# Two-layer graph attention over degree-sorted neighbours with layer normalisation

A Trainium2 kernel in Tile, and a series of changes to it. Each change is traced through the code, then its result is given.

Rows are ranked by degree and handled in tiles of 128, each with `SLOTS[t]` neighbour columns whose table rows are gathered into `ring` chunks of `CHUNK` = 2 slots. In layer 0, VectorE takes the dot products in `dots`, adds the mask `neg` and runs a softmax whose exponential is on ScalarE; ScalarE then builds diagonal matrices from the weights. TensorE sums the gathered rows through those matrices into two PSUM tiles per part, in 64 by 64 array tiles. A unit may be split into two parts, whose sums are brought together in `whole` before projection and normalisation. Generators and the `events` heap filled by `due` set the order in which the code issues this work, and Tile adds the semaphores and hands out the slots.

## The inputs

The reference program's inputs, by name, type and shape:

~~~text
x: float32 [8, 2048, 256]
adj: int32 [2048, 2048]
L0_gnn_W1: float32 [256, 256]
L0_gnn_W2: float32 [256, 256]
L0_gnn_W3: float32 [256, 256]
L1_gnn_W: float32 [256, 256]
L1_gnn_a: float32 [128]
~~~

## The kernel

This version passes the check below. Parts that the changes do not touch are left out, as marked.

~~~python
import math
from collections import deque
from contextlib import ExitStack
from functools import partial
from heapq import heappop, heappush
import concourse.bass as bass
import concourse.tile as tile
from concourse import mybir
from concourse.bass import ts
from concourse.masks import make_identity
from concourse._compat import with_exitstack
F32 = mybir.dt.float32
BF16 = mybir.dt.bfloat16
I32 = mybir.dt.int32
I16 = mybir.dt.int16
I8 = mybir.dt.int8
AF = mybir.ActivationFunctionType
ALU = mybir.AluOpType
AX = mybir.AxisListType
PSUM = bass.MemoryType.PSUM
AT = bass.IndirectOffsetOnAxis
P = 128
ALPHA = 0.2
EPS = 1e-5
H = 4
D = 64
MASKED = -127.0
DOWN = 2.0**-60
UP = 2.0**60
LOWEST = -3.0e38
SLOTS = (36, 23, 22, 20, 20, 19, 18, 17, 17, 16, 16, 15, 14, 14, 13, 11)
MAIN = 26
EXTRA = SLOTS[0] - MAIN
CHUNK = 2
RING = 16
MORE = 3
SPLIT = 16
LATE = 6
SLACK = (9, 4)
AHEAD = 2
SHARE = 5
FAR = float(2**16)
class Weights:
    def __init__(self, nc, const, tmp, ps_tile, w1, w2, w3, wq, a, C, tag, homes=None):
        KC = C // P
        self.ident = const.tile([P, P], F32, tag="ident", name=f"{tag}ident")
        make_identity(nc, self.ident)
        self.mhalf = const.tile([P, 1], F32, tag="mhalf", name=f"{tag}mhalf")
        nc.gpsimd.memset(self.mhalf, -0.5)
        self.roots = const.tile([P, 2], F32, tag="roots", name=f"{tag}roots")
        nc.gpsimd.memset(self.roots[:, 0:1], EPS)
        nc.gpsimd.memset(self.roots[:, 1:2], -math.log(2.0) / 3.0)
        if homes is None:
            homes = [const.tile([P, KC, C], F32, tag=n, name=f"{tag}{n}_sb") for n in ("A", "w3")]
        self.A, self.w3 = homes
        self.sqs = const.tile([P, KC, C + 3 * H], F32, tag="wqs", name=f"{tag}wqs")
        self.wqs = self.sqs[:, :, H:]
        a_bc = const.tile([P, 2 * D], F32, tag="a_bc", name=f"{tag}a_bc")
        w12 = tmp.tile([P, 2, KC, C], F32, tag="t", name=f"{tag}w12")
# ... lines 60 to 65 left out
    def products(self):
        nc, tmp, ps_tile, C, tag = self.of
        w12, a_bc = self.given
        KC = C // P
        wT = tmp.tile([P, 2, KC, C], F32, tag="t", name=f"{tag}wT")
# ... lines 71 to 90 left out
        for k in range(KC):
            for j in range(2):
                prod = tmp.tile([P, H, D], F32, tag="t", name=f"{tag}wa_{k}_{j}")
# ... lines 94 to 103 left out
    def rows_of(self, nc, const, j, C):
        self.wd = const.tile([P, C // P, P], F32, tag="wd", name="wd")
        nc.gpsimd.memset(self.wd, 0.0)
        for k in range(C // P):
            nc.vector.tensor_copy(
                self.wd[:, k, :].rearrange("p (h r) -> p h r", h=H)[:, :, 0],
                self.wqs[:, k, C + (1 - j) * H : C + (2 - j) * H],
            )
# ... lines 112 to 124 left out
):
    nc = tc.nc
    B, N, C = x.shape
    NT = N // P
    KC = C // P
    HB = B // 2
    HC = HB * C
    MOST = 2 + MAIN // 2 + EXTRA
    HG = HB * H
    HW = HC // 2
    CD = C + H
    QW = 2 * CD
    offs = [sum(SLOTS[:t]) for t in range(NT)]
    total = sum(SLOTS)
    const = ctx.enter_context(tc.tile_pool(name="const", bufs=1))
    ring = ctx.enter_context(tc.tile_pool(name="ring", bufs=RING + MORE))
    xrp = ctx.enter_context(tc.tile_pool(name="xres", bufs=4))
    wp = ctx.enter_context(tc.tile_pool(name="wide", bufs=4))
    ep = ctx.enter_context(tc.tile_pool(name="e", bufs=3))
    dp = ctx.enter_context(tc.tile_pool(name="diag", bufs=4))
    sp = ctx.enter_context(tc.tile_pool(name="small", bufs=4))
    ps = ctx.enter_context(tc.tile_pool(name="ps", bufs=4, space=PSUM))
    psa = ctx.enter_context(tc.tile_pool(name="psa", bufs=4, space=PSUM))
    def ps_tile(name):
        return ps.tile([P, 512], F32, tag="ps", name=name)
    def acc_tile(name):
        return psa.tile([P, 512], F32, tag="acc", name=name)
    def ring_tile(name):
        return ring.tile([P, CHUNK * 2 * QW], F32, tag="ring", name=name)
    def wide_tile(name):
        return wp.tile([P, 2 * QW], F32, tag="t", name=name)
    def gather(dst, table, index):
        nc.gpsimd.indirect_dma_start(
            out=dst, out_offset=None, in_=table, in_offset=AT(ap=index, axis=0),
            bounds_check=table.shape[0] - 1, oob_is_err=False,
        )
    def scatter(group, table, index, src):
        nc.gpsimd.engine_nop()
        ins = nc.gpsimd.indirect_dma_start(
            out=table, out_offset=AT(ap=index, axis=0), in_=src, in_offset=None
        )
        tc.declare_no_dep(ins.ins, group=group, reason="no row is written twice")
        tc.add_to_no_dep_group(group, ins.ins)
    xg = [tc.dram_tile([N, HC], F32, name=f"xg_{h}") for h in range(2)]
    edges = tc.dram_tile([N, N], I16, name="edges")
    x1s = [tc.dram_tile([N, HC], F32, name=f"x1s_{h}") for h in range(2)]
    qg = [tc.dram_tile([N, 2 * QW], F32, name=f"qg_{h}") for h in range(2)]
    own_d = [tc.dram_tile([N, HG], F32, name=f"own_{h}") for h in range(2)]
# ... lines 173 to 175 left out
    setup.__enter__()
    held = [ring_tile(f"held_{i}") for i in range(MORE)]
    kept = held[2][:, : 2 * KC * C].rearrange("p (i k c) -> p i k c", i=2, k=KC)
    q_rows = held[2][:, 2 * KC * C :][:, : 2 * (QW + 2 * H)].rearrange("p (r w) -> p r w", r=2)
    w = Weights(nc, const, wp, ps_tile, w1, w2, w3, wq, a, C, "", (kept[:, 0], kept[:, 1]))
    ident = w.ident
    g_rows = held[0][:, : 2 * HC].rearrange("p (i c) -> p i c", i=2)
    xo_rows, hs_rows = held[1][:, :HC], held[1][:, HC : 2 * HC]
    twice = const.tile([P, 64], F32, tag="twice", name="twice")
    nc.vector.tensor_tensor(twice, ident[:, :64], ident[:, 64:], ALU.add)
    adjs = []
    for it in range(NT):
        r = ring_tile(f"adj_{it}")
        nc.sync.dma_start(r[:, :N].bitcast(I32), adj[ts(it, P), :])
        adjs.append(r)
    count = xrp.tile([P, N], I16, tag="xr", name="count")
    nc.gpsimd.iota(count, pattern=[[1, N]], base=1, channel_multiplier=0)
    ids = const.tile([P, NT], F32, tag="ids", name="ids")
    nc.gpsimd.iota(
        ids, pattern=[[P, NT]], base=0, channel_multiplier=1, allow_small_or_imprecise_dtypes=True
    )
    meta = g_rows[:, 0, : NT * 8].rearrange("p (t n) -> p t n", n=8)
    nc.gpsimd.memset(meta, 0.0)
    one = const.tile([P, 1], F32, tag="one", name="one")
    nc.gpsimd.memset(one, 1.0)
    ones = const.tile([P, P], F32, tag="ones", name="ones")
    nc.gpsimd.memset(ones, 1.0)
    deg = const.tile([P, NT], F32, tag="deg", name="deg")
    junk = hs_rows.bitcast(BF16)[:, :N]
    def numbered(r):
        v = r.bitcast(I16)[:, :N]
        nc.vector.scalar_tensor_tensor(v, r[:, :N].bitcast(I32), 0.0, count, ALU.is_gt, ALU.mult)
        return v
    for it in range(NT):
        v = numbered(adjs[it])
        nc.gpsimd.memset(adjs[it][:, N // 2 :], 0.0)
        nc.scalar.activation(junk, v, AF.Sign, accum_out=deg[:, it : it + 1])
        nc.sync.dma_start(edges[ts(it, P), :], v)
# ... lines 214 to 216 left out
    key = const.tile([P, NT], F32, tag="key", name="key")
    nc.vector.scalar_tensor_tensor(key, deg, float(N), ids, ALU.mult, ALU.subtract)
    nkey = const.tile([P, NT], F32, tag="nkey", name="nkey")
# ... lines 220 to 222 left out
    for c in range(NT // 4):
        nc.vector.tensor_tensor(
            spread[:, ts(c, 512)].rearrange("p (t n) -> p t n", t=4),
            ident.unsqueeze(1).to_broadcast([P, 4, P]),
            key[:, ts(c, 4)].unsqueeze(2).to_broadcast([P, 4, P]),
            ALU.mult,
        )
        pk = ps_tile(f"ps_key_{c}")
        nc.tensor.matmul(pk, lhsT=ones, rhs=spread[:, ts(c, 512)], start=True, stop=True)
        nc.scalar.copy(keys[:, ts(c, 512)], pk)
    rank = const.tile([P, NT], F32, tag="rank", name="rank")
    ranki = const.tile([P, NT], I32, tag="ranki", name="ranki")
    sign = const.tile([P, NT // 2], F32, tag="sign", name="sign")
# ... lines 236 to 258 left out
    ranked = const.tile([P, 2, NT], F32, tag="ranked", name="ranked")
# ... lines 260 to 265 left out
    order = const.tile([P, NT], I32, tag="order", name="order")
    nc.vector.tensor_copy(order, ranked[:, 0, :])
    degs = ranked[:, 1, :]
    orderR = const.tile([P, NT, 2], I32, tag="orderR", name="orderR")
    orderP = const.tile([P, NT, 2], I32, tag="orderP", name="orderP")
    half = const.tile([P, NT, 2], F32, tag="half", name="half")
    oidx = const.tile([P, 2, 2, NT, 2], I32, tag="oidx", name="oidx")
    idx = const.tile([P, total], I32, tag="idx", name="idx")
    neg = const.tile([P, total], F32, tag="neg", name="neg")
# ... lines 275 to 294 left out
    def checks():
# ... lines 296 to 312 left out
        most = const.tile([P, 1], F32, tag="most", name="most")
# ... lines 314 to 323 left out
    def root(mv, name):
        _, var = mv
        z = sp.tile([P, HB], F32, tag="z", name=f"z_{name}", bufs=2)
        nc.scalar.activation(z, var, AF.Ln, bias=w.roots[:, 0:1], scale=1.0 / C)
        nc.scalar.activation(z, z, AF.Exp, bias=w.roots[:, 1:2], scale=-0.5)
        return z
    def factors(mv, z, name):
        mean, var = mv
        rstd = sp.tile([P, HB], F32, tag="rstd", name=f"rstd_{name}")
        nc.vector.scalar_tensor_tensor(rstd, z, 1.0 / C, z, ALU.mult, ALU.mult)
        nc.vector.scalar_tensor_tensor(rstd, var, EPS * C, rstd, ALU.add, ALU.mult)
        nc.vector.scalar_tensor_tensor(
            rstd, rstd, 3.0 * 2.0 ** (-2.0 / 3.0), z, ALU.subtract, ALU.mult, reverse0=True
        )
        nmr = sp.tile([P, HB], F32, tag="nmr", name=f"nmr_{name}")
        nc.vector.scalar_tensor_tensor(nmr, mean, -1.0, rstd, ALU.mult, ALU.mult)
        return rstd, nmr
    def normalise(dst, y, b, rstd, nmr):
        nc.scalar.activation(
            dst[:, b, :], y[:, b, :], AF.Identity,
            bias=nmr[:, b : b + 1], scale=rstd[:, b : b + 1],
        )
    def due(distance, stage, *args):
        heappush(events, (clock[0] + distance, len(stamps), partial(stage, *args)))
        stamps.append(None)
    def turn(src, name, dst):
        for i in range(2):
            pt = ps_tile(f"ps_t_{name}_{i}")
            for j in range(4):
                nc.tensor.transpose(pt[:, ts(j, P)], src[:, ts(4 * i + j, P)], ident)
            due(2, nc.scalar.copy, dst[:, ts(i, 512)], pt)
# ... lines 355 to 367 left out
    class Part:
        def __init__(self, at, K, extra):
            self.at, self.K, self.extra = at, K, extra
            self.main = K - extra
            self.wide = self.main + (EXTRA if extra else 0)
            self.plan = [[at + self.main]] if extra else []
            for k in range(0, self.main, CHUNK):
                self.plan.append([at + i for i in range(k, min(k + CHUNK, self.main))])
        def where(self, k):
            c, i = divmod(k, CHUNK)
            return c + self.extra, i
# ... lines 379 to 408 left out
    def chunk_job(u, i, c):
        cols = u.parts[i].plan[c]
        n = len(cols)
        r = ring_tile(f"s_{u.name}_{i}_{c}")
        table = (xg, qg)[u.layer][u.h]
        rows = r[:, : CHUNK * table.shape[1]].rearrange("p (s w) -> p s w", s=CHUNK)
        for i_, k in enumerate(cols):
            o = offs[u.t] + k
            gather(rows[:, i_, :], table[:, :], idx[:, o : o + 1])
        u.chunks[i].append((rows, n, clock[0]))
    def pump():
        while jobs and credits[0] > 0 and jobs[0][0]():
            credits[0] -= 1
            jobs.popleft()[1]()
    listed = [False] * NT
    loaded = {}
    def list_job(t):
        r = ring_tile(f"nb_{t}")
        if t in up[:3]:
            gather(r[:, :N].bitcast(I32), adj, order[:, t : t + 1])
        else:
            gather(r.bitcast(I16)[:, :N], edges[:, :], order[:, t : t + 1])
        loaded[t] = r
    def neighbours(t):
# ... lines 433 to 443 left out
        some = sp.tile([P, 128], F32, tag="some", name=f"some_{t}", bufs=1)[:, : 8 * blocks]
# ... lines 445 to 450 left out
        m = sp.tile([P, 40], F32, tag="m", name=f"m_{t}", bufs=2)
# ... lines 452 to 457 left out
        far = sp.tile([P, 40], F32, tag="far", name=f"far_{t}", bufs=2)[:, :K]
# ... lines 459 to 466 left out
    place = const.tile([P, EXTRA], F32, tag="place", name="place")
    bad = const.tile([P, NT + 4], F32, tag="bad", name="bad")
    numbered_extras = [False]
    def pause(n):
        at = clock[0] + n
        while clock[0] < at:
            yield
    def extras(m, o):
# ... lines 475 to 477 left out
        F, G = F[:, : EXTRA + 2], G[:, : EXTRA + 2]
# ... lines 479 to 499 left out
        pt = ps_tile("ps_extras")
        nc.tensor.transpose(pt[:, :P], one_of, ident)
        nc.tensor.matmul(pt[:, P : P + EXTRA + 2], lhsT=one_of, rhs=F, start=True, stop=True)
        yield from pause(2)
        nc.vector.tensor_copy(of_one, pt[:, :P])
        nc.vector.tensor_copy(G, pt[:, P : P + EXTRA + 2])
        nc.vector.tensor_tensor(end, p, G[:, 0:1], ALU.subtract)
        nc.vector.tensor_scalar(place, row[:, :EXTRA], end, None, ALU.is_equal)
        nc.vector.tensor_scalar(place, place, G[:, 1:2], None, ALU.mult)
        nc.vector.tensor_tensor(F[:, 2:], G[:, 2:], place, ALU.mult)
# ... lines 510 to 513 left out
        )
        numbered_extras[0] = True
    def own_rows(u):
        u.xo = xo_rows
        gather(u.xo, xg[u.h][:, :], order[:, u.t : u.t + 1])
    def before0(u):
# ... lines 520 to 522 left out
        u.xr = xrp.tile([P, 2, HW], F32, tag="xr", name=f"xr_{u.name}")
        for r in range(2):
            for c in range(2):
                nc.sync.dma_start(
                    u.xr[64 * c : 64 * c + 64, r, :], xo[64 * r : 64 * r + 64, ts(c, HW)]
                )
        for _ in range(4):
            yield
        xT = wide_tile(f"xT_{u.name}")
        turn(xo, f"x_{u.name}", xT)
        u.turned = True
        for _ in range(4):
            yield
# ... lines 536 to 538 left out
        project(
            xT, w.A, f"g_{u.name}", 2, lambda i, pp: nc.scalar.copy(u.g[:, ts(i, 512)], pp)
        )
        for _ in range(5):
            yield
        u.ready = True
    def dots(u, rows, others, into):
        for b in range(HB):
            jt = sp.tile([P, C], BF16, tag="j", name=f"j_{u.name}_{clock[0]}_{b}", bufs=4)
            nc.vector.tensor_tensor_reduce(
                out=jt,
                in0=rows[:, ts(b, C)],
                in1=others(b),
                scale=1.0,
                scalar=0.0,
                op0=ALU.mult,
                op1=ALU.add,
                accum_out=into(b),
            )
    def logits0(u):
        while not u.ready:
            yield 0
        for i, part in enumerate(u.parts):
            n, o = f"{u.name}_{i}", offs[u.t] + part.at
            K = part.wide
            if i == 0:
                both = ep.tile([P, 2, HB, MOST], F32, tag="e", name=f"e_{n}")
# ... lines 566 to 568 left out
            for k in range(part.main):
                if i == 0 and k == part.main - 4 and u.parts[-1].extra:
                    due(0, spread_g, u)
                c, s = part.where(k)
                while len(u.chunks[i]) <= c:
                    yield 0
                while clock[0] < u.chunks[i][c][2] + 3:
                    yield 0
                dots(
                    u,
                    u.chunks[i][c][0][:, s, :],
                    lambda b: u.g[:, ts(b, C)],
                    lambda b, k=k: e[:, b, 1 + k : 2 + k],
                )
                yield 1
            while part.extra and not u.placed:
                yield 0
            p = e[:, :, 1 : 1 + K]
            nc.vector.scalar_tensor_tensor(p, p, ALPHA, p, ALU.mult, ALU.max)
            nc.vector.tensor_tensor(
                p, p, neg[:, o : o + K].unsqueeze(1).to_broadcast([P, HB, K]), ALU.add
            )
            v = p
            if i:
                v = e[:, :, : 1 + K]
                nc.vector.tensor_copy(e[:, :, 0], u.m[0])
            m = sp.tile([P, HG], F32, tag="m1", name=f"m_{n}")[:, :HB]
            u.m.append(m)
            nc.vector.tensor_reduce(m, v, AX.X, ALU.max)
            nc.vector.tensor_tensor(
                v, v, m.unsqueeze(2).to_broadcast([P, HB, v.shape[2]]), ALU.subtract
            )
            due(2, nc.scalar.activation, v, v, AF.Exp)
            due(4, weights0, u, i, K, e, m)
            yield 0
    def spread_g(u):
        u.gx = [ps_tile(f"ps_gx_{u.name}_{i}") for i in range(2)]
        for i in range(2):
            nc.tensor.matmul(
                u.gx[i], lhsT=one_of, rhs=u.g[:, ts(i, 512)], start=True, stop=True
            )
    def extra_logits0(u, i, e):
        main = u.parts[i].main
        while not u.chunks[i] or u.gx is None:
            yield 0
        while clock[0] < u.chunks[i][0][2] + 3:
            yield 0
        b = wide_tile(f"xe_{u.name}")
        x, ex = b[:, :HB], b[:, 16 : 16 + HB * EXTRA]
        ex = ex.rearrange("p (b k) -> p b k", b=HB)
        dots(
            u,
            u.chunks[i][0][0][:, 0, :],
            lambda b: u.gx[b // 2][:, ts(b % 2, C)],
            lambda b: x[:, b : b + 1],
        )
        nc.vector.tensor_tensor(
            ex,
            x.unsqueeze(2).to_broadcast([P, HB, EXTRA]),
            place.unsqueeze(1).to_broadcast([P, HB, EXTRA]),
            ALU.mult,
        )
        def to_rows():
            pe = ps_tile(f"ps_xe_{u.name}")[:, : HB * EXTRA]
            nc.tensor.matmul(
                pe, lhsT=of_one, rhs=b[:, 16 : 16 + HB * EXTRA], start=True, stop=True
            )
            due(2, into_place, pe)
        def into_place(pe):
            nc.vector.tensor_copy(
                e[:, :, 1 + main : 1 + main + EXTRA], pe.rearrange("p (b k) -> p b k", b=HB)
            )
            u.placed = True
        due(1, to_rows)
        yield 1
    def weights0(u, i, K, e, m):
        p = v = e[:, :, 1 : 1 + K]
        sm = sp.tile([P, HG], F32, tag="s1", name=f"s_{u.name}_{i}")[:, :HB]
# ... lines 647 to 649 left out
        nc.vector.tensor_reduce(sm, v, AX.X, ALU.add)
        if i == len(u.parts) - 1:
            nc.vector.reciprocal(sm, sm)
            v = e[:, :, : 1 + K] if i else p
            nc.vector.tensor_tensor(
                v, v, sm.unsqueeze(2).to_broadcast([P, HB, v.shape[2]]), ALU.mult
            )
            if i:
                due(2, spread_shares, u, e[:, :, 0])
            if u.parts[i].extra:
                due(2, extra_weights0, u, p[:, :, K - EXTRA :])
        u.s.append(sm)
        u.p[i] = p
    def extra_weights0(u, p):
        pw = ps_tile(f"ps_xw_{u.name}")[:, : HB * EXTRA].rearrange("p (b k) -> p b k", b=HB)
        nc.tensor.matmul(pw, lhsT=one_of, rhs=p, start=True, stop=True)
        def select():
            b = wide_tile(f"xw_{u.name}")
            x, wx = b[:, 16 : 16 + HB * EXTRA].rearrange("p (b k) -> p b k", b=HB), b[:, :HB]
            nc.vector.tensor_tensor(
                x, pw, place.unsqueeze(1).to_broadcast([P, HB, EXTRA]), ALU.mult
            )
            nc.vector.tensor_reduce(wx, x, AX.X, ALU.add)
            u.wx = wx
        due(2, select)
    def spread_shares(u, f):
        G = 2 if u.layer == 0 else HG // 2
        fs = sp.tile([P, 2, G], F32, tag=f"f{u.layer}", name=f"f_{u.name}", bufs=2 - u.layer)
        for r in range(2):
            rr = slice(64 * r, 64 * r + 64)
            pf = ps_tile(f"ps_f_{u.name}_{r}")[:, :G]
            for c in range(2):
                nc.tensor.matmul(
                    pf[64 * c : 64 * c + 64],
                    lhsT=ident[rr, rr],
                    rhs=f[rr, ts(c, G)],
                    start=True,
                    stop=True,
                    tile_position=(64 * r, 64 * c),
                )
            due(2, nc.scalar.copy, fs[:, r, :], pf)
        u.fs = fs
    def add_slot(acc, k, K, rows, diag):
        for j in range(1 if diag is None else 2):
            for c in range(2):
                for r in range(2):
                    rr = slice(64 * r, 64 * r + 64)
                    if diag is None:
                        out, lhsT = acc[r][64 * c : 64 * c + 64, :], ident[rr, rr]
                        rhs = rows[rr, ts(c, 2 * CD)].rearrange("p (j w) -> p j w", j=2)[:, :, :C]
                    else:
                        out, lhsT = acc[r][64 * c : 64 * c + 64, ts(j, C)], diag[rr, 2 * c + j, :]
                        rhs = rows[rr, ts(2 * c + j, C)]
                    nc.tensor.matmul(
                        out,
                        lhsT=lhsT,
                        rhs=rhs,
                        start=(k == 0 and j == 0),
                        stop=(k == K - 1 and (j == 1 or diag is None)),
                        tile_position=(64 * r, 64 * c),
                    )
    def add_extra(acc, rows, lhsT, width):
        for r in range(2):
            for j in range(2 * C // width):
                for c in range(2):
                    rhs = rows[:, ts(2 * c + j, C)]
                    if width > C:
                        rhs = rows[:, ts(c, 2 * CD)].rearrange("p (j w) -> p j w", j=2)[:, :, :C]
                    nc.tensor.matmul(
                        acc[r][64 * c : 64 * c + 64, ts(j, width)],
                        lhsT=lhsT(r, c, j),
                        rhs=rhs,
                        start=False,
                        stop=(j == 2 * C // width - 1),
                        tile_position=(0, 64 * c),
                    )
    def weighted():
        for u in units:
            for i, part in enumerate(u.parts):
                while u.p[i] is None:
                    yield 0
                if u.layer == 1:
                    yield from scaled(u, i, part)
                    continue
                for k in range(part.main):
                    diag = dp.tile([P, HB, 64], F32, tag="dg", name=f"dg_{u.name}_{i}_{k}")
                    for b in range(HB):
                        nc.scalar.activation(
                            diag[:, b, :], twice, AF.Copy, scale=u.p[i][:, b, k : k + 1]
                        )
                    u.diags.append(diag)
                    yield 1
                if part.extra:
                    while u.wx is None:
                        yield 0
                    both = []
                    for r in range(2):
                        both.append(
                            dp.tile([P, HB, 64], F32, tag="dg", name=f"dg_{u.name}_x_{r}")
                        )
                        for b in range(HB):
                            nc.scalar.activation(
                                both[r][:, b, :], of_one[:, ts(r, 64)], AF.Copy,
                                scale=u.wx[:, b : b + 1],
                            )
                    u.diags.append(both)
                    yield 1
    def scaled(u, i, part):
        chunks = -(-part.main // CHUNK)
        def rows_of(c):
            rows, n, _ = u.chunks[i][c]
            v = rows[:, :n, :].rearrange("p s (b w) -> p (s b) w", b=HB)
            return n * HB, v[:, :, :C].rearrange("p a (g d) -> p a g d", d=D)
        def operands(c, p):
            n, v = rows_of(c + part.extra)
            pv = p[:, c * CHUNK : c * CHUNK + n // HB, :]
            return n, v, pv.rearrange("p k (b g) -> p (k b) g", b=HB)
        def by_columns(c, a):
            _, v, pv = operands(c, u.ps[i])
            for g in range(H):
                nc.scalar.activation(
                    v[:, a, g, :], v[:, a, g, :], AF.Copy, scale=pv[:, a, g : g + 1]
                )
        for c in range(chunks):
            if c % SHARE == 0 and c + SHARE - 1 < chunks:
                for a in range(operands(c + SHARE - 1, u.ps[i])[0]):
                    due(a, by_columns, c + SHARE - 1, a)
            n, v, pv = operands(c, u.p[i])
            if c % SHARE != SHARE - 1:
                nc.vector.tensor_tensor(
                    v, v, pv.unsqueeze(3).to_broadcast([P, n, H, D]), ALU.mult
                )
            u.done[i] = c + 1
            yield n // HB
        if part.extra:
# ... lines 785 to 788 left out
            nc.vector.tensor_tensor(
                v, v, wx.unsqueeze(3).to_broadcast([P, n, H, D]), ALU.mult
            )
            u.done[i] = chunks + 1
            yield 1
    def sums0(u):
        u.accs = []
        for i, part in enumerate(u.parts):
            acc = None
            for k in range(part.K):
                while len(u.diags) <= part.at + k:
                    yield 0
                if acc is None:
                    acc = [acc_tile(f"acc_{u.name}_{i}_{r}") for r in range(2)]
                diag = u.diags[part.at + k]
                c, s = part.where(k) if k < part.main else (0, 0)
                rows, n, _ = u.chunks[i][c]
                if k < part.main:
                    add_slot(acc, k, part.K, rows[:, s, :], diag)
                else:
                    add_extra(
                        acc, rows[:, 0, :], lambda r, c, j: diag[r][:, 2 * c + j, :], C
                    )
                if s == n - 1:
                    credits[0] += 1
                if i == 1 and k == 4:
                    u.hs = hs_rows
                    for r in range(2):
                        for j in range(2):
                            nc.scalar.activation(
                                u.hs[:, ts(2 * r + j, C)], u.accs[0][r][:, ts(j, C)], AF.Copy,
                                scale=u.fs[:, r, j : j + 1],
                            )
                yield 1
            u.accs.append(acc)
    def after0(u):
        h, t, n = u.h, u.t, u.name
        def whole():
            if len(u.parts) == 2:
                for r in range(2):
                    v = u.hs[:, ts(r, HW)]
                    nc.vector.tensor_tensor(v, v, u.accs[1][r], ALU.add)
            else:
                u.hs = hs_rows
                for r in range(2):
                    nc.scalar.copy(u.hs[:, ts(r, HW)], u.accs[0][r])
        def turn_h():
            u.hT = wide_tile(f"hT_{n}")
            turn(u.hs, f"h_{n}", u.hT)
        def project_h():
            u.y = wide_tile(f"y0_{n}")[:, :HC]
            u.yb = u.y.rearrange("p (b c) -> p b c", b=HB)
            u.st = sp.tile([P, 2, nc.vector.BN_STATS_DIM], F32, tag="st", name=f"st_{n}")
            project(u.hT, w.w3, f"h_{n}", 3, residual)
# ... lines 843 to 854 left out
        def roots():
            u.z = root(u.mv, n)
            due(2, scales)
        def scales():
            u.scales = factors(u.mv, u.z, n)
            due(2, norms, 0)
            due(3, norms, 2)
        def norms(b0):
            for b in (b0, b0 + 1):
                normalise(u.yb, u.yb, b, *u.scales)
            if b0:
                nc.sync.dma_start(x1s[h][ts(t, P), :], u.y)
                due(2, turn_x)
        def turn_x():
            u.x1T = wide_tile(f"x1T_{n}")
            turn(u.y, f"x1_{n}", u.x1T)
            due(4, queries, 0)
            due(6, queries, 1)
        def queries(r):
            if r == 0:
                u.qrow = q_rows
            for j in range(2):
                i = 2 * r + j
                pq = ps_tile(f"ps_q_{n}_{i}")
                for k in range(KC):
                    nc.tensor.matmul(
                        pq[:, : C + 2 * H],
                        lhsT=u.x1T[:, ts(i * KC + k, P)],
# ... lines 883 to 886 left out
                due(
                    2, nc.scalar.copy, u.qrow[:, r, ts(j, CD + H)], pq[:, : CD + H]
                )
            if r == 1:
                due(3, own_terms)
        def own_terms():
            for c in range(2):
                for j in range(2):
                    nc.sync.dma_start(
                        own_d[h][ts(t, P), ts(2 * c + j, H)].rearrange("(r p) g -> p r g", r=2),
                        u.qrow[64 * c : 64 * c + 64, :, j * (QW + H) : j * (QW + H) + H],
                    )
            late.append((clock[0] + 1, store))
        def store():
            for r in range(2):
                scatter(
                    f"q{h}",
                    qg[h].rearrange("n (q c) -> (n q) c", q=2),
                    orderP[:, t, r : r + 1],
                    u.qrow[:, r, H : H + QW],
                )
            tabled[0] += 1
            if tabled[0] == 2 * NT:
                credits[0] += MORE
        split = len(u.parts) == 2
        at = 4 if split else 2
        due(at, whole)
        due(at + 2, turn_h)
        due(at + 6, project_h)
    def before1(u):
        h, t = u.h, u.t
        u.own = sp.tile([P, HG], F32, tag="own", name=f"own_{u.name}")
        nc.sync.dma_start(u.own, own_d[h][ts(t, P), :])
        u.ready = True
        yield
    def logits1(u):
        while not u.ready:
            yield 0
        for i, part in enumerate(u.parts):
            n = f"{u.name}_{i}"
            so = u.own.rearrange("p (b g) -> p b g", b=HB)
            e = ep.tile([P, part.wide + 2 * i, HG], F32, tag="e", name=f"e_{n}")
            for c in range(len(part.plan)):
                while len(u.chunks[i]) <= c:
                    yield 0
                while clock[0] < u.chunks[i][c][2] + 5:
                    yield 0
                rows, ns, _ = u.chunks[i][c]
                if part.extra and c == 0:
                    extra_logits1(u, i, e, rows)
                    yield 1
                    continue
                k = i + (c - part.extra) * CHUNK
                nc.vector.tensor_tensor(
                    e[:, k : k + ns, :].rearrange("p s (b g) -> p s b g", b=HB),
                    rows[:, :ns, :].rearrange("p s (b w) -> p s b w", b=HB)[:, :, :, C:],
                    so.unsqueeze(1).to_broadcast([P, ns, HB, H]),
                    ALU.add,
                )
                yield ns
            while part.extra and not u.placed:
                yield 0
            maxima1(u, i, part, e)
            yield 0
    def extra_logits1(u, i, e, rows):
        k, wide = i + u.parts[i].main, [P, EXTRA, HG]
        b = wide_tile(f"xe_{u.name}")
        x, ex = b[:, :HG], b[:, HG : HG + EXTRA * HG]
        nc.vector.tensor_copy(
            x.rearrange("p (b g) -> p b g", b=HB),
            rows[:, 0, :].rearrange("p (b w) -> p b w", b=HB)[:, :, C:],
        )
        nc.vector.tensor_tensor(
            ex.rearrange("p (k c) -> p k c", k=EXTRA),
            x.unsqueeze(1).to_broadcast(wide),
            place.unsqueeze(2).to_broadcast(wide),
            ALU.mult,
        )
        def to_rows():
            pe = ps_tile(f"ps_xe_{u.name}")[:, : EXTRA * HG]
            nc.tensor.matmul(pe, lhsT=of_one, rhs=ex, start=True, stop=True)
            due(2, into_place, pe)
        def into_place(pe):
            nc.vector.tensor_tensor(
                e[:, k : k + EXTRA, :],
                pe.rearrange("p (k c) -> p k c", k=EXTRA),
                u.own.unsqueeze(1).to_broadcast(wide),
                ALU.add,
            )
            u.placed = True
        due(1, to_rows)
    def maxima1(u, i, part, e):
        K = part.wide
# ... lines 980 to 987 left out
        m = sp.tile([P, HG], F32, tag="m1", name=f"m1_{n}")
# ... lines 989 to 995 left out
    def weights1(u, i, part, e):
# ... lines 997 to 1002 left out
        sm = sp.tile([P, HG], F32, tag="s1", name=f"s1_{n}")
# ... lines 1004 to 1007 left out
            def normal(dst, src):
                nc.vector.tensor_tensor(
                    dst, src, sm.unsqueeze(1).to_broadcast([P, src.shape[1], HG]), ALU.mult
                )
# ... lines 1012 to 1043 left out
    def share_of_first(u):
        u.v = wide_tile(f"v_{u.name}")[:, :HC]
        for r in range(2):
            nc.vector.tensor_tensor(
                u.v[:, ts(r, HW)].rearrange("p (a d) -> p a d", d=D),
                u.accs[0][r].rearrange("p (a d) -> p a d", d=D),
                u.fs[:, r, :].unsqueeze(2).to_broadcast([P, HG // 2, D]),
                ALU.mult,
            )
    def sums1(u):
        u.xr = xrp.tile([P, 2, HW], F32, tag="xr", name=f"xr_{u.name}")
# ... lines 1055 to 1075 left out
    def after1(u):
# ... lines 1077 to 1079 left out
        u.st = sp.tile([P, 2, nc.vector.BN_STATS_DIM], F32, tag="st", name=f"st_{n}")
        split = len(u.parts) == 2
        def whole():
            u.r = u.accs[-1]
            if split:
                u.r = [u.v[:, ts(r, HW)] for r in range(2)]
                for r in range(2):
                    nc.vector.tensor_tensor(u.r[r], u.r[r], u.accs[1][r], ALU.add)
        def exponentials():
            u.ex = wide_tile(f"ex_{n}")[:, :HC]
            for r in range(2):
                nc.scalar.activation(u.ex[:, ts(r, HW)], u.r[r], AF.Exp)
        def below():
            nc.scalar.activation(u.ex, u.ex, AF.Relu, bias=one, scale=-1.0)
        def less():
            nc.vector.tensor_tensor(u.xf, u.xf, u.ex, ALU.subtract)
# ... lines 1096 to 1106 left out
        def roots():
            u.z = root(u.mv, n)
            due(2, scales)
        def scales():
            u.scales = factors(u.mv, u.z, n)
            due(2, norms, 0)
            due(3, norms, 2)
        def norms(b0):
            if b0 == 0:
                u.o = wide_tile(f"o_{n}")[:, :HC].rearrange("p (b c) -> p b c", b=HB)
            for b in (b0, b0 + 1):
                normalise(u.o, u.yb, b, *u.scales)
            if b0:
                late.append((clock[0] + LATE, store))
        def store():
            for r in range(2):
                for j in range(2):
                    scatter(
                        "out",
                        out.rearrange("b n c -> (b n) c"),
                        oidx[:, h, j, t, r : r + 1],
                        u.o[:, 2 * r + j, :],
                    )
# ... lines 1130 to 1162 left out
    def all_logits():
        for u in units:
            yield from logits[u.layer](u)
            scored[0] += 1
# ... lines 1167 to 1241 left out
):
    nc = tc.nc
    B, N, C = x.shape
    NT = N // P
    KC = C // P
    NCH = N // 512
    const = ctx.enter_context(tc.tile_pool(name="gconst", bufs=1))
    maskp = ctx.enter_context(tc.tile_pool(name="gmask", bufs=1))
    xp = ctx.enter_context(tc.tile_pool(name="gxrow", bufs=NT))
    widep = ctx.enter_context(tc.tile_pool(name="gwide", bufs=2 * H))
    valp = ctx.enter_context(tc.tile_pool(name="gval", bufs=1))
    tp = ctx.enter_context(tc.tile_pool(name="gt", bufs=4))
    ptp = ctx.enter_context(tc.tile_pool(name="gpT", bufs=2))
    ep = ctx.enter_context(tc.tile_pool(name="gepi", bufs=2))
    sp = ctx.enter_context(tc.tile_pool(name="gsmall", bufs=8))
    ps = ctx.enter_context(tc.tile_pool(name="gps", bufs=3, space=PSUM))
    psa = ctx.enter_context(tc.tile_pool(name="gpsa", bufs=2, space=PSUM))
    def ps_tile(name):
        return ps.tile([P, 1024], F32, tag="ps", name=name)
    def wide_tile(name):
        return widep.tile([P, N], F32, tag="wide", name=name)
# ... lines 1263 to 1266 left out
    mask = maskp.tile([P, NT, N], I8, tag="mask", name="gmask")
    for it in range(NT):
        t = tp.tile([P, N], I32, tag="t", name=f"gadj_{it}")
        nc.scalar.dma_start(t, adj[ts(it, P), :])
        nc.vector.tensor_scalar(mask[:, it, :], t, 0.0, MASKED, ALU.is_le, ALU.mult)
    def batch(b):
        xrows = []
        for it in range(NT):
            t = xp.tile([P, C], F32, tag="x", name=f"gx_{it}")
            nc.sync.dma_start(t, x[b, ts(it, P), :])
            xrows.append(t)
        def transpose_rows(dst, name):
            for g in range(NT // 4):
                pt = ps_tile(f"gps_x_{name}_{g}").rearrange("p (k n) -> p k n", k=KC)
                for j in range(4):
                    for k in range(KC):
                        nc.tensor.transpose(
                            pt[:, k, ts(j, P)], xrows[4 * g + j][:, ts(k, P)], ident
                        )
                nc.vector.tensor_copy(dst[0][:, ts(g, 512)], pt[:, 0, :])
                nc.scalar.copy(dst[1][:, ts(g, 512)], pt[:, 1, :])
        def transpose_p(t, name):
            pT = ptp.tile([P, NT, P], F32, tag="pT", name=f"gpT_{name}")
            for half in range(2):
                pt = ps_tile(f"gps_t_{name}_{half}").rearrange("p (j n) -> p j n", n=P)
                for j in range(8):
                    nc.tensor.transpose(pt[:, j, :], t[:, ts(half * 8 + j, P)], ident)
                nc.scalar.copy(pT[:, ts(half, 8), :], pt)
            return pT
        def masked_max(t, it, name):
            mx = sp.tile([P, 1], F32, tag="mx", name=f"gmx_{name}")
# ... lines 1298 to 1307 left out
            nm = sp.tile([P, 1], F32, tag="nm", name=f"gnm_{name}")
            nc.vector.tensor_scalar_mul(nm, mx, -1.0)
            return nm
        def layernorm(y, dst, name):
            st = sp.tile([P, nc.vector.BN_STATS_DIM], F32, tag="st", name=f"gst_{name}")
            nc.vector.bn_stats(st, y)
            mv = sp.tile([P, nc.vector.BN_AGGR_DIM], F32, tag="mv", name=f"gmv_{name}")
            nc.vector.bn_aggr(mv, st)
            rstd = sp.tile([P, 1], F32, tag="rstd", name=f"grstd_{name}")
            nc.gpsimd.tensor_scalar_add(rstd, mv[:, 1:2], EPS)
            nc.gpsimd.tensor_tensor(rstd, rstd, w.mhalf, ALU.pow)
            nc.vector.tensor_scalar(dst, y, mv[:, 0:1], rstd, ALU.subtract, ALU.mult)
# ... lines 1320 to 1335 left out
        h3 = valp.tile([P, NT, C], F32, tag="val", name="gh3")
# ... lines 1337 to 1348 left out
        for it in range(NT):
            t = tp.tile([P, N], F32, tag="t", name=f"gt0_{it}")
# ... lines 1351 to 1364 left out
            sm = sp.tile([P, 1], F32, tag="sm0", name=f"gsm0_{it}")
            nc.scalar.activation(t, t, AF.Exp, bias=nm, accum_out=sm)
            pT = transpose_p(t, f"0_{it}")
            acc = psa.tile([P, 512], F32, tag="acc", name=f"gacc0_{it}")[:, :C]
# ... lines 1369 to 1372 left out
            rs = sp.tile([P, 1], F32, tag="rs0", name=f"grs0_{it}")
            nc.vector.reciprocal(rs, sm)
            u = ep.tile([P, C], F32, tag="u", name=f"gu0_{it}")
            nc.scalar.activation(u, acc, AF.Relu, scale=rs)
            y = ep.tile([P, C], F32, tag="y", name=f"gy0_{it}")
# ... lines 1378 to 1381 left out
        dT = tp.tile([P, N], F32, tag="t", name="gdT")
# ... lines 1383 to 1394 left out
        q = valp.tile([P, NT, C], F32, tag="val", name="gq")
        s = sp.tile([P, NT, H], F32, tag="s", name="gs", bufs=1)
# ... lines 1397 to 1417 left out
        for it in range(NT):
            sm = sp.tile([P, H], F32, tag="sm1", name=f"gsm1_{it}")
            acc = psa.tile([P, 512], F32, tag="acc", name=f"gacc1_{it}")[:, :C]
            for h in range(H):
                t = tp.tile([P, N], F32, tag="t", name=f"gt1_{it}_{h}")
# ... lines 1423 to 1436 left out
            rs = sp.tile([P, H], F32, tag="rs1", name=f"grs1_{it}")
            nc.vector.reciprocal(rs, sm)
            u = ep.tile([P, C], F32, tag="u", name=f"gu1_{it}")
# ... lines 1440 to 1445 left out
            n = ep.tile([P, C], F32, tag="n", name=f"gn_{it}")
            nc.vector.tensor_scalar_min(n, u, 0.0)
            nc.scalar.activation(n, n, AF.Exp)
            y = ep.tile([P, C], F32, tag="y", name=f"gy1_{it}")
# ... lines 1450 to 1467 left out
):
    nc = tc.nc
    flagp = ctx.enter_context(tc.tile_pool(name="flag", bufs=1))
    flag = flagp.tile([1, 1], I32, tag="flag", name="flag")
# ... lines 1472 to 1477 left out
_INS = ["x", "adj", "L0_gnn_W1", "L0_gnn_W2", "L0_gnn_W3", "L1_gnn_W", "L1_gnn_a"]
def kernel(**inputs):
# ... lines 1480 to 1486 left out
    for name in _INS:
        v = _np.ascontiguousarray(inputs[name])
        arrays[f"in_{name}_dram"] = v
        args.append(
            nc.dram_tensor(
# ... lines 1492 to 1495 left out
    args.append(nc.dram_tensor("out_0_dram", shape, F32, kind="ExternalOutput").ap())
# ... lines 1497 to 1501 left out
~~~

## The check

Each version is built for the chip and then run in the instruction-level simulator with its race detector on. The run must end, and the outputs must be finite and agree with the reference within bounds. A version can fail by a data race (a PSUM bank conflict among them), a semaphore race, a deadlock, NaN or inf, wrong values, a read of memory that it has not written, or a refusal by the build. The simulator fills memory that was never written with NaN and refuses most reads of bytes that still belong to an earlier tile. Tile gives a tile its slot at its first write; tiles of one tag take their slots in the order in which the code first writes them, while other ready work may be reordered; a deadlock over slots is found when the kernel is built.

## Change 1, to the kernel above

~~~diff
--- before.py
+++ after.py
@@ -585,9 +585,6 @@
                 yield 0
             p = e[:, :, 1 : 1 + K]
             nc.vector.scalar_tensor_tensor(p, p, ALPHA, p, ALU.mult, ALU.max)
-            nc.vector.tensor_tensor(
-                p, p, neg[:, o : o + K].unsqueeze(1).to_broadcast([P, HB, K]), ALU.add
-            )
             v = p
             if i:
                 v = e[:, :, : 1 + K]
@@ -635,8 +632,12 @@
             )
             due(2, into_place, pe)
         def into_place(pe):
-            nc.vector.tensor_copy(
-                e[:, :, 1 + main : 1 + main + EXTRA], pe.rearrange("p (b k) -> p b k", b=HB)
+            o = offs[u.t] + u.parts[i].at + main
+            nc.vector.tensor_tensor(
+                e[:, :, 1 + main : 1 + main + EXTRA],
+                pe.rearrange("p (b k) -> p b k", b=HB),
+                neg[:, o : o + EXTRA].unsqueeze(1).to_broadcast([P, HB, EXTRA]),
+                ALU.add,
             )
             u.placed = True
         due(1, to_rows)
~~~

The change drops the addition of `neg` over all `K` columns of `p` in `logits0` and has `into_place` add `neg` to the `EXTRA` columns as it writes them into `e`. Two things are to be checked: whether `into_place` takes the columns of `neg` that belong to the `EXTRA` columns it writes, and whether the unused slots among the first `part.main` columns are masked before the maximum and `AF.Exp`.

`logits0` sets `o = offs[u.t] + part.at`, and the dropped addition paired column `1 + x` of `e` with column `o + x` of `neg`. `into_place` writes `e` from column `1 + main` and reads `neg` from `offs[u.t] + u.parts[i].at + main`, `EXTRA` = 36 - 26 = 10 columns on both sides. The pairing is unchanged, and the later `ALPHA` step only scales a negative mask by 0.2, so the extra columns stay masked.

A main column of `e` is written by `dots` with `scalar=0.0`. After it come the `ALPHA` line, `nc.vector.tensor_reduce(m, v, AX.X, ALU.max)`, the subtraction and `AF.Exp`, and none of them reads `neg`. All 128 rows of a tile have `SLOTS[t]` columns, so a row with fewer neighbours carries an unmasked score in its spare ones.

That score enters the maximum and leaves `AF.Exp` as a weight. `weights0` reduces such weights into `sm`, `weighted` puts them into `diag` for every `k` below `part.main`, and `add_slot` adds the matching rows. The attention sums contain neighbours that do not exist, so the values are wrong.

Verdict: it gives wrong values.

Result: the version gave wrong values.

~~~text
output 0 (8, 2048, 256): relative error 1.618e-01 (under 2e-2 is asked for); farthest at (2, 841, 8): 3.966804265975952 for -1.8497135639190674
~~~

## Change 2, to the kernel above

~~~diff
--- before.py
+++ after.py
@@ -181,6 +181,8 @@
     ident = w.ident
     g_rows = held[0][:, : 2 * HC].rearrange("p (i c) -> p i c", i=2)
     xo_rows, hs_rows = held[1][:, :HC], held[1][:, HC : 2 * HC]
+    for r in held[:2]:
+        nc.gpsimd.memset(r[:, 2 * HC :], 0.0)
     twice = const.tile([P, 64], F32, tag="twice", name="twice")
     nc.vector.tensor_tensor(twice, ident[:, :64], ident[:, 64:], ALU.add)
     adjs = []
@@ -542,7 +544,7 @@
         for _ in range(5):
             yield
         u.ready = True
-    def dots(u, rows, others, into):
+    def dots(u, rows, others, into, first=0.0):
         for b in range(HB):
             jt = sp.tile([P, C], BF16, tag="j", name=f"j_{u.name}_{clock[0]}_{b}", bufs=4)
             nc.vector.tensor_tensor_reduce(
@@ -550,7 +552,7 @@
                 in0=rows[:, ts(b, C)],
                 in1=others(b),
                 scale=1.0,
-                scalar=0.0,
+                scalar=first,
                 op0=ALU.mult,
                 op1=ALU.add,
                 accum_out=into(b),
@@ -585,9 +587,6 @@
                 yield 0
             p = e[:, :, 1 : 1 + K]
             nc.vector.scalar_tensor_tensor(p, p, ALPHA, p, ALU.mult, ALU.max)
-            nc.vector.tensor_tensor(
-                p, p, neg[:, o : o + K].unsqueeze(1).to_broadcast([P, HB, K]), ALU.add
-            )
             v = p
             if i:
                 v = e[:, :, : 1 + K]
@@ -635,8 +634,12 @@
             )
             due(2, into_place, pe)
         def into_place(pe):
-            nc.vector.tensor_copy(
-                e[:, :, 1 + main : 1 + main + EXTRA], pe.rearrange("p (b k) -> p b k", b=HB)
+            o = offs[u.t] + u.parts[i].at + main
+            nc.vector.tensor_tensor(
+                e[:, :, 1 + main : 1 + main + EXTRA],
+                pe.rearrange("p (b k) -> p b k", b=HB),
+                neg[:, o : o + EXTRA].unsqueeze(1).to_broadcast([P, HB, EXTRA]),
+                ALU.add,
             )
             u.placed = True
         due(1, to_rows)
@@ -708,7 +711,9 @@
                         stop=(k == K - 1 and (j == 1 or diag is None)),
                         tile_position=(64 * r, 64 * c),
                     )
-    def add_extra(acc, rows, lhsT, width):
+    def joined(u):
+        return u.h == 0 and len(u.parts) == 2
+    def add_extra(acc, rows, lhsT, width, last=True):
         for r in range(2):
             for j in range(2 * C // width):
                 for c in range(2):
@@ -720,7 +725,7 @@
                         lhsT=lhsT(r, c, j),
                         rhs=rhs,
                         start=False,
-                        stop=(j == 2 * C // width - 1),
+                        stop=(last and j == 2 * C // width - 1),
                         tile_position=(0, 64 * c),
                     )
     def weighted():
@@ -803,11 +808,12 @@
                 diag = u.diags[part.at + k]
                 c, s = part.where(k) if k < part.main else (0, 0)
                 rows, n, _ = u.chunks[i][c]
+                last = not (i == 1 and joined(u))
                 if k < part.main:
-                    add_slot(acc, k, part.K, rows[:, s, :], diag)
+                    add_slot(acc, k, part.K + (not last), rows[:, s, :], diag)
                 else:
                     add_extra(
-                        acc, rows[:, 0, :], lambda r, c, j: diag[r][:, 2 * c + j, :], C
+                        acc, rows[:, 0, :], lambda r, c, j: diag[r][:, 2 * c + j, :], C, last
                     )
                 if s == n - 1:
                     credits[0] += 1
@@ -823,8 +829,22 @@
             u.accs.append(acc)
     def after0(u):
         h, t, n = u.h, u.t, u.name
+        def join():
+            for r in range(2):
+                for c in range(2):
+                    nc.tensor.matmul(
+                        u.accs[1][r][64 * c : 64 * c + 64, :],
+                        lhsT=ident[:, ts(c, 64)],
+                        rhs=u.hs[:, ts(r, HW)],
+                        start=False,
+                        stop=True,
+                        tile_position=(0, 64 * c),
+                    )
         def whole():
-            if len(u.parts) == 2:
+            if joined(u):
+                for r in range(2):
+                    nc.scalar.copy(u.hs[:, ts(r, HW)], u.accs[1][r])
+            elif len(u.parts) == 2:
                 for r in range(2):
                     v = u.hs[:, ts(r, HW)]
                     nc.vector.tensor_tensor(v, v, u.accs[1][r], ALU.add)
@@ -910,6 +930,8 @@
                 credits[0] += MORE
         split = len(u.parts) == 2
         at = 4 if split else 2
+        if joined(u):
+            due(0, join)
         due(at, whole)
         due(at + 2, turn_h)
         due(at + 6, project_h)
~~~

The change zeroes the tails of `held[:2]`, gives `dots` a parameter `first`, moves the `neg` addition from `logits0` to `into_place`, and lets `join` add `u.hs` into `u.accs[1]` by matmul. Two things are to be checked: whether every unused main slot of `e` receives its `neg` before `AF.Exp`, and whether `join` adds each row of `u.hs` once to the matching row of `u.accs[1]`.

`dots` now ends in `first=0.0` and passes `scalar=first`. Its two callers, in `logits0` and `extra_logits0`, still give four arguments: `u`, the rows and two lambdas. So `first` is 0.0 in every call. The addition over `neg[:, o : o + K]` is gone from `logits0`, and `into_place` adds `neg` only to the `EXTRA` columns from `1 + main` on.

Between `dots` and `AF.Exp` a main column therefore meets the `ALPHA` line, the maximum and the subtraction, but no mask. A row with fewer neighbours than slots keeps an unmasked score in each spare one. `weights0` counts its exponential in `sm`, `weighted` scales `diag` by it, and `add_slot` adds the row. Layer 0 hands on wrong sums.

In `join`, `ident[:, ts(c, 64)]` selects rows 64c to 64c + 63 of `u.hs[:, ts(r, HW)]` and lands them on the same partitions of `u.accs[1][r]`. Four matmuls cover 128 rows in both halves once, so this place is right and cannot repair the weights.

Verdict: it gives wrong values.

Result: the version gave wrong values.

~~~text
output 0 (8, 2048, 256): relative error 1.404e-01 (under 2e-2 is asked for); farthest at (1, 116, 8): 3.7556042671203613 for -1.4488965272903442
~~~

## Change 3, to the kernel above

~~~diff
--- before.py
+++ after.py
@@ -181,6 +181,8 @@
     ident = w.ident
     g_rows = held[0][:, : 2 * HC].rearrange("p (i c) -> p i c", i=2)
     xo_rows, hs_rows = held[1][:, :HC], held[1][:, HC : 2 * HC]
+    for r in held[:2]:
+        nc.gpsimd.memset(r[:, 2 * HC :], 0.0)
     twice = const.tile([P, 64], F32, tag="twice", name="twice")
     nc.vector.tensor_tensor(twice, ident[:, :64], ident[:, 64:], ALU.add)
     adjs = []
@@ -708,7 +710,9 @@
                         stop=(k == K - 1 and (j == 1 or diag is None)),
                         tile_position=(64 * r, 64 * c),
                     )
-    def add_extra(acc, rows, lhsT, width):
+    def joined(u):
+        return u.h == 0 and len(u.parts) == 2
+    def add_extra(acc, rows, lhsT, width, last=True):
         for r in range(2):
             for j in range(2 * C // width):
                 for c in range(2):
@@ -720,7 +724,7 @@
                         lhsT=lhsT(r, c, j),
                         rhs=rhs,
                         start=False,
-                        stop=(j == 2 * C // width - 1),
+                        stop=(last and j == 2 * C // width - 1),
                         tile_position=(0, 64 * c),
                     )
     def weighted():
@@ -803,11 +807,12 @@
                 diag = u.diags[part.at + k]
                 c, s = part.where(k) if k < part.main else (0, 0)
                 rows, n, _ = u.chunks[i][c]
+                last = not (i == 1 and joined(u))
                 if k < part.main:
-                    add_slot(acc, k, part.K, rows[:, s, :], diag)
+                    add_slot(acc, k, part.K + (not last), rows[:, s, :], diag)
                 else:
                     add_extra(
-                        acc, rows[:, 0, :], lambda r, c, j: diag[r][:, 2 * c + j, :], C
+                        acc, rows[:, 0, :], lambda r, c, j: diag[r][:, 2 * c + j, :], C, last
                     )
                 if s == n - 1:
                     credits[0] += 1
@@ -823,8 +828,22 @@
             u.accs.append(acc)
     def after0(u):
         h, t, n = u.h, u.t, u.name
+        def join():
+            for r in range(2):
+                for c in range(2):
+                    nc.tensor.matmul(
+                        u.accs[1][r][64 * c : 64 * c + 64, :],
+                        lhsT=ident[:, ts(c, 64)],
+                        rhs=u.hs[:, ts(r, HW)],
+                        start=False,
+                        stop=True,
+                        tile_position=(0, 64 * c),
+                    )
         def whole():
-            if len(u.parts) == 2:
+            if joined(u):
+                for r in range(2):
+                    nc.scalar.copy(u.hs[:, ts(r, HW)], u.accs[1][r])
+            elif len(u.parts) == 2:
                 for r in range(2):
                     v = u.hs[:, ts(r, HW)]
                     nc.vector.tensor_tensor(v, v, u.accs[1][r], ALU.add)
@@ -910,6 +929,8 @@
                 credits[0] += MORE
         split = len(u.parts) == 2
         at = 4 if split else 2
+        if joined(u):
+            due(0, join)
         due(at, whole)
         due(at + 2, turn_h)
         due(at + 6, project_h)
~~~

The change zeroes the tails of `held[:2]` and, for split units of half 0, replaces the vector addition in `whole` by matmuls in `join` that accumulate `u.hs` into `u.accs[1]`, followed by a copy. Two things are to be checked: whether `join` adds each row of `u.hs` once to the matching row of the still open sum, and whether the memsets touch only columns that no live view of `held` uses.

In part 1 of a joined unit `last` is false. `add_slot` then gets `part.K + 1`, so its `k`, at most `part.K - 1`, never sets `stop`, and `add_extra` holds `stop` back too. `join` is due at distance 0, `whole` at 4. `ident[:, ts(c, 64)]` takes rows 64c to 64c + 63 of `u.hs[:, ts(r, HW)]` to the same partitions of `u.accs[1][r]`, over all 512 columns; two `r` and two `c` cover everything once. Slot 0 has already written those columns, so `start=False` adds, and the Trainium skill's PSUM page says matmul writes land in issue order. `stop=True` closes both partition halves before `nc.scalar.copy` reads. The `acc` tiles of part 1 are still read at distance 4, so the pool of 4 holds.

With `C` = `H` * `D` = 256 and `HB` = 4, `2 * HC` is 2048 and a ring tile has 2 * 2 * 520 = 2080 columns. `g_rows` ends at 2048, `xo_rows` at 1024, `hs_rows` at 2048; `meta` and `junk` lie inside them. The memsets touch only columns 2048 to 2079 of `held[0]` and `held[1]`. They are now the first writes of these two tiles; 3 `held` and 16 `adj` tiles fill the `RING + MORE` = 19 slots, so none of these first writes waits for a slot.

Verdict: it passes the check.

Result: the version passed the check.
